# A change to a kernel

A Trainium2 kernel in raw Bass. Each change is traced through the code before it is run; then its result is given, and at the end why.

## The inputs

The reference program's inputs, by name, type and shape:

~~~text
x: float32 [3125, 512]
src: int32 [50000]
dst: int32 [50000]
edge_weight: float32 [50000]
L0_gnn_W_self: float32 [512, 512]
L0_gnn_b_self: float32 [512]
L0_gnn_W_neigh: float32 [512, 512]
L0_gnn_gamma: float32 [512]
L0_gnn_beta: float32 [512]
L0_gnn_alpha: float32 []
L1_gnn_weight: float32 [512, 512]
L1_gnn_bias: float32 [512]
L2_gnn_W_self1: float32 [512, 512]
L2_gnn_W_neigh1: float32 [512, 512]
L2_gnn_b1: float32 [512]
L2_gnn_W_self2: float32 [512, 512]
L2_gnn_W_neigh2: float32 [512, 512]
L2_gnn_b2: float32 [512]
L3_gnn_Wq: float32 [512, 512]
L3_gnn_Wk: float32 [512, 512]
L3_gnn_Wv: float32 [512, 512]
L3_gnn_Wo: float32 [512, 512]
L3_gnn_ln1_g: float32 [512]
L3_gnn_ln1_b: float32 [512]
L3_gnn_ln2_g: float32 [512]
L3_gnn_ln2_b: float32 [512]
L3_gnn_W1: float32 [512, 128]
L3_gnn_b1: float32 [128]
L3_gnn_W2: float32 [128, 512]
L3_gnn_b2: float32 [512]
~~~

## The kernel

This version passes the check below. Parts that the changes do not touch are left out, as marked.

~~~python
from contextlib import ExitStack
import numpy as np
import concourse.bass as bass
from concourse import mybir
ALU = mybir.AluOpType
ACT = mybir.ActivationFunctionType
AX = mybir.AxisListType
F32 = mybir.dt.float32
I32 = mybir.dt.int32
P = 128
N = 3125
E = 50000
D = 512
KD = D // P
H = 8
DK = D // H
DFF = 128
NT = -(-N // P)
TILES = NT + 1
LAST = N - (NT - 1) * P
ROWS = TILES * P
GROUP = 16
GROUPS = -(-(E + NT * (P - 1)) // P // GROUP) + (1 if (E + NT * (P - 1)) // P % GROUP == 0 else 0)
CHUNKS = GROUPS * GROUP
HALVES = GROUPS // 2
NAT = -(-E // (P * 56)) * 56
SPARE = 2
PITCH = CHUNKS + SPARE
# ... lines 29 to 34 stand in the diff
assert CHUNKS == 416 and TILES == GROUPS and GROUPS % 2 == 0 and NAT == 392
class Chain:
    def __init__(self, eng, sem):
        self.eng, self.sem, self.count, self.loop = eng, sem, 0, 0
    def then(self, ins):
        ins.then_inc(self.sem, 1)
        self.count += 1
        self.eng.wait_ge(self.sem, self.loop + self.count)
# ... lines 43 to 48 left out
    def enter(self, i, steps):
        self.loop, self.steps, self.first = i * steps, steps, self.count
    def leave(self, times):
        assert self.count - self.first == self.steps, (self.count - self.first, self.steps)
        self.count = self.first + self.steps * times
        self.loop = 0
def over_groups(eng, body):
    with eng.Fori(0, HALVES - 1) as i:
        body(i, False)
    body(HALVES - 1, True)
def regs(nc, eng, row, at, n, top):
    return nc.values_load_multi_w_load_instructions(
        row[0:1, bass.ds(at, n)], engines=(eng.engine,), min_val=0, max_val=top,
        skip_runtime_bounds_check_because="worked out on the chip within these bounds")[1]
def build(nc, x, edges, src_nat, dst_nat, w_nat, l0_ws, l0_bs, l0_wn, l0_g, l0_b, l0_alpha,
          l1_w, l1_b, l2_ws1, l2_wn1, l2_b1, l2_ws2, l2_wn2, l2_b2,
          wq, wk, wv, wo, ln1_g, ln1_b, ln2_g, ln2_b, w1, b1, w2, b2, out):
    with ExitStack() as ctx:
        def sb(name, shape, dt=F32):
            return ctx.enter_context(nc.sbuf_tensor(name, shape, dt))
        def sem(name):
            return ctx.enter_context(nc.semaphore(name))
# ... lines 71 to 76 left out
        X = sb("X", [P, TILES, D])
        ACC = sb("ACC", [P, TILES, D])
        R = sb("R", [P, TILES, D])
        G = sb("G", [P, RING, D])
        WA = sb("WA", [P, KD, D])
        WB = sb("WB", [P, KD, D])
        OHX = sb("OHX", [P, OH_RING + 2, P])
        iota = sb("iota", [P, P])
        ident = sb("ident", [P, P])
        VEC = sb("VEC", [P, 2, D])
        XT = sb("XT", [P, KD, P])
        XS = sb("XS", [P, D])
        rec = sb("rec", [P, CHUNKS, 2], I32)
        tile_d = sb("tile_d", [P, CHUNKS], I32)
# ... lines 91 to 93 left out
        small = sb("small", [P, 48])
# ... lines 95 to 97 left out
        alpha = small[:, 30:31]
        ones = small[:, 31:32]
        eps = small[:, 28:29]
        stat = [small[:, 0:12], small[:, 12:24]]
        recf = rec[:, :, :].bitcast(F32)
        accf = ACC[:, :, :].rearrange("p t d -> p (t d)")
        rf = R[:, :, :].rearrange("p t d -> p (t d)")
        count = rf[:, 13000:13032]
        XN = [G[:, 0, :], G[:, 1, :]]
        XTW = [G[:, 2 + i, :].rearrange("p (k n) -> p k n", k=KD) for i in range(2)]
        Y = [G[:, 4, :], G[:, 5, :]]
        T1 = [G[:, 6, :], XS[:, :]]
        T2 = [G[:, 7, :], XT[:, :, :].rearrange("p k n -> p (k n)")]
        OH = [OHX[:, i, :] for i in range(OH_RING)]
# ... lines 112 to 115 left out
        blank = accf[:, NT * NAT:NT * NAT + PITCH * 4]
        tiles_s = accf[:, NT * NAT + PITCH * 4:NT * NAT + PITCH * 4 + CHUNKS].bitcast(I32)
        t128 = VEC[:, 1, 0:CHUNKS]
        vec = [rf[:, 3328 + n * D:3328 + (n + 1) * D] for n in range(5)]
        AN, XTA, T1A, T2A = ([G[:, 2 * n + h, :] for h in range(2)] for n in range(4))
        XP, XTB, XB, TB = ([rf[:, 5888 + (2 * n + h) * D:5888 + (2 * n + h + 1) * D] for h in range(2)]
# ... lines 122 to 127 stand in the diff
        psR = [bank[0], bank[1], bank[4], bank[5]]
        psT, psS = bank[2], bank[3]
        psTP = bank[2:4]
        psY = bank[4:6]
        psD, psQ = bank[6], bank[7]
        s_const = sem("s_const")
# ... lines 134 to 153 left out
        g_landed = [sem(f"g_landed{i}") for i in range(RING)]
# ... lines 155 to 180 left out
        v_out = [sem("v_out0"), sem("v_out1")]
        a_tp = sem("a_tp")
        a_oht = sem("a_oht")
        a_q = sem("a_q")
        a_mul = sem("a_mul")
        s_tick, s_tick2 = sem("s_tick"), sem("s_tick2")
# ... lines 187 to 201 stand in the diff
        fa_turned = sem("fa_turned")
        fa_copied = sem("fa_copied")
        fa_out = sem("fa_out")
        fa_normed = sem("fa_normed")
        fa_scaled = sem("fa_scaled")
        fa_beside = sem("fa_beside")
# ... lines 208 to 220 left out
        def across(v):
            return v.rearrange("(a n) -> a n", a=1).broadcast_to([P, v.shape[0]])
        @block.sync
        def _(sp):
            sp.dma_start(rf[:, 0:NAT].bitcast(I32), dst_nat).then_inc(s_nat, 16)
            sp.dma_start(rf[:, NAT:2 * NAT].bitcast(I32), src_nat).then_inc(s_nat, 16)
            sp.dma_start(rf[:, 2 * NAT:3 * NAT], w_nat).then_inc(s_nat, 16)
# ... lines 228 to 234 left out
            sp.dma_start(X[0:LAST, NT - 1, :], x[(NT - 1) * P:N, :]).then_inc(s_x, 16)
            sp.dma_start(WB[:, :, :], wrows(l0_ws)).then_inc(s_w["ws0"], 16)
            sp.dma_start(VEC[:, 0, :], across(l0_bs)).then_inc(s_v["sum0"], 16)
            sp.dma_start(alpha, l0_alpha.broadcast_to([P, 1])).then_inc(s_v["sum0"], 16)
            sp.wait_ge(s_rows, 1)
            with sp.Fori(0, HALVES) as i:
                for half in range(2):
                    g = 2 * i + half
                    off = regs(nc, sp, row2, g * GROUP, GROUP, E)
                    for j in range(GROUP):
                        if j == 0:
                            sp.wait_ge(s_rec[half], i * 16 * GROUP)
                        sp.dma_start(rec[:, bass.ds(g * GROUP + j, 1), :],
                                     edges[bass.ds(off[j], P), :].unsqueeze(1)).then_inc(s_rec[half], 16)
# ... lines 249 to 257 left out
            sp.dma_start(rf[:, 0:CHUNKS * 4].rearrange("p (c f) -> p c f", f=4),
# ... lines 259 to 276 left out
            sp.dma_start(WA[:, :, :], wrows(wo)).then_inc(s_w["wo"], 16)
            with sp.Fori(0, HALVES) as i:
                for half in range(2):
                    t = 2 * i + half
                    sp.wait_ge(v_staged, t + 1)
                    sp.dma_start(vtable[bass.ds(t * P, P), :], VEC[:, half, :]).then_inc(v_out[half], 16)
# ... lines 283 to 289 stand in the diff
            with sp.Fori(0, NT - 1) as t:
                sp.wait_ge(f_out, t + 1)
                sp.dma_start(out[bass.ds(t * P, P), :].unsqueeze(1), X[:, bass.ds(t, 1), :]).then_inc(s_out, 16)
            sp.wait_ge(f_out, NT)
            sp.dma_start(out[(NT - 1) * P:N, :], X[0:LAST, NT - 1, :]).then_inc(s_out, 16)
            sp.wait_ge(s_out, 16 * NT)
        @block.gpsimd
        def _(pool):
            chain = Chain(pool, pool_chain)
            pool.memset(X[:, NT - 1:TILES, :], 0.0).then_inc(s_const, 1)
# ... lines 300 to 302 left out
            chain.then(pool.memset(empty[:, :, 1:2], float(NT * P)))
            pool.sem_inc(s_blank, 1)
            chain.then(pool.memset(ident[:, :], 0.0))
            pool.affine_select(out=ident[:, :], in_=ident[:, :], compare_op=ALU.not_equal, fill=1.0,
                               base=0, pattern=[[-1, P]], channel_multiplier=1).then_inc(s_const, 1)
            pool.iota(iota[:, :], pattern=[[1, P]], base=0, channel_multiplier=0,
                      allow_small_or_imprecise_dtypes=True).then_inc(s_const, 1)
            pool.memset(eps, EPS)
            pool.memset(ones, 1.0).then_inc(s_const, 1)
            pool.memset(OHX[:, 0, :], 1.0).then_inc(s_const, 1)
            chain.then(pool.memset(OHX[:, 1, :], 0.0))
            pool.affine_select(out=OHX[:, 1, :], in_=OHX[:, 1, :], compare_op=ALU.is_ge, fill=1.0,
                               base=0, pattern=[[-1, P]], channel_multiplier=1).then_inc(s_const, 1)
            def gathers(q, rows, idx):
                base = q * CHUNKS
                with pool.Fori(0, HALVES) as i:
                    for half in range(2):
                        g = 2 * i + half
                        if q == 0:
                            pool.wait_ge(s_rec[half], (i + 1) * 16 * GROUP)
                            at = bass.ds(g * GROUP, GROUP)
                            pool.tensor_copy(recf[:, at, 1], rec[:, at, 1]).then_inc(s_float, 1)
# ... lines 325 to 333 left out
                        pool.wait_ge(s_stage, q * GROUPS + g + 1)
                        for j in range(GROUP):
                            pool.wait_ge(g_free, base + g * GROUP + j + 1)
                            pool.sem_inc(s_tick, 1)
                            pool.indirect_dma_start(
                                out=G[:, j % RING, :], out_offset=None, in_=rows,
                                in_offset=bass.IndirectOffsetOnAxis(ap=stage_idx[:, half, j:j + 1], axis=0))\
                                .then_inc(g_landed[j % RING], 16)
                            if q == 0 and j % 2:
                                if j == 1:
                                    pool.wait_ge(s_scat_in, 2 * g + 2)
                                    pool.sem_inc(s_tick, 1)
# ... lines 346 to 349 left out
            def table_ready(m):
                for half in range(2):
                    pool.wait_ge(tab[half], 16 * HALVES * (m + 1))
                if m:
                    pool.wait_ge(d_done, m)
            def clear(m):
                for i in range(HALVES):
                    pool.wait_ge(acc_read, (m - 1) * HALVES + i + 1)
                    pool.memset(ACC[:, 2 * i:2 * i + 2, :], 0.0).then_inc(cleared, 1)
            def by_dst(g):
                return rec[:, bass.ds(g * GROUP, GROUP), 0]
# ... lines 361 to 364 left out
            rest = range(SCAT * GROUPS, NAT)
            for n, c in enumerate(rest):
                scatter(nrec[:, c, :], npos[:, c:c + 1], c % 2)
                if (n + 1) % (len(rest) // HALVES) == 0 and (n + 1) // (len(rest) // HALVES) <= HALVES:
                    i = (n + 1) // (len(rest) // HALVES) - 1
                    pool.wait_ge(acc_read, i + 1)
                    pool.memset(ACC[:, 2 * i:2 * i + 2, :], 0.0).then_inc(cleared, 1)
            idx_s = rf[:, CHUNKS * 4:CHUNKS * 5].bitcast(I32)
            table_ready(1)
            pool.wait_ge(s_srcidx, 1)
            gathers(1, table[1], lambda g: idx_s[:, bass.ds(g * GROUP, GROUP)])
# ... lines 376 to 379 left out
            table_ready(3)
            gathers(3, table[3], by_dst)
            table_ready(4)
            gathers(4, table[4], by_dst)
            pool.wait_ge(m_in, 5)
            for i in range(HALVES):
# ... lines 386 to 392 stand in the diff
                    for h in range(2):
                        pool.wait_ge(fb_normed, 2 * b + h + 1)
                        chain.lag(pool.tensor_tensor(TB[h], TB[h], vec[2], ALU.mult))
                    chain.settle()
                    for h in range(2):
                        pool.tensor_tensor(TB[h], TB[h], vec[3], ALU.add).then_inc(fb_scaled, 1)
                if a is not None:
                    for h in range(2):
                        pool.wait_ge(fa_normed, 2 * a + h + 1)
                        chain.lag(pool.tensor_tensor(T2A[h], T2A[h], vec[0], ALU.mult))
# ... lines 403 to 405 left out
                    for h in range(2):
                        pool.wait_ge(fa_scaled, 2 * a + h + 1)
                        pool.sem_inc(s_tick, 1)
# ... lines 409 to 411 left out
            with pool.Fori(1, HALVES) as i:
                chain.enter(i - 1, 4)
                rounds(i, i - 1)
                chain.leave(HALVES - 1)
            rounds(None, HALVES - 1)
        @block.scalar
        def _(act):
# ... lines 419 to 430 left out
            def products(m, i, queries):
                for h in range(2):
                    t = 2 * i + h
                    act.wait_ge(y_done, 2 + m * TILES + t + 1)
                    act.wait_ge(tab[h], (m * HALVES + i) * 16)
# ... lines 436 to 438 left out
                    act.activation(Y[h], psY[h][:, :], ACT.Copy).then_inc(y_copied, 1)
                for h in range(2):
                    t = 2 * i + h
                    act.wait_ge(y_copied, 2 + m * TILES + t + 1)
                    act.dma_start(table[m][bass.ds(t * P, P), :], Y[h]).then_inc(tab[h], 16)
            def dense(m, lns, keep=None, queries=False):
                def step(i, before):
# ... lines 446 to 466 left out
            def beside(q, source, values=False):
                k = SELF[q]
                with act.Fori(0, HALVES) as i:
                    for half in range(2):
# ... lines 471 to 479 left out
                        act.activation(XT[:, :, :].rearrange("p k n -> p (k n)"), psT[:, :], ACT.Copy)\
                            .then_inc(xt_ready, 1)
                        if q == 4:
# ... lines 483 to 485 left out
                            act.activation(VEC[:, half, :], psS[:, :], ACT.Copy).then_inc(v_staged, 1)
                        if q == 0:
                            act.wait_ge(part_ready, t + 1)
                            act.activation(VEC[:, 1, bass.ds(t * GROUP, GROUP)], bank[6 + half][:, 0:GROUP],
                                           ACT.Copy).then_inc(part_copied, 1)
            def scores(i, half, chunks):
                for j in chunks:
                    a = (2 * i + half) * GROUP + j
                    act.wait_ge(a_tp, OH_RING + a + 1)
                    act.wait_ge(a_q, a + 1)
                    act.activation(OHT[j % 2], psY[j % 2][:, 0:P], ACT.Copy).then_inc(a_oht, 1)
# ... lines 497 to 500 left out
            beside(0, X)
            dense(1, 2, keep=X)
            dense(2, 1, keep=X)
            beside(2, X)
            dense(3, 0, keep=R)
# ... lines 506 to 552 stand in the diff
                for h in range(HV, H):
                    slot = G[:, j % RING, h * DK:(h + 1) * DK]
                    last = act.activation(slot, slot, ACT.Copy, scale=rf[:, bass.ds((g * GROUP + j) * H + h, 1)])
                last.then_inc(c_mul2, 1)
            for j in range(4):
                weighted(0, j)
            def values(i, end):
                for half in range(2):
# ... lines 561 to 564 left out
                    act.wait_ge(part_ready, GROUPS + g + 1)
                    act.activation(zparts[:, bass.ds(g * GROUP * H, GROUP * H)], bank[6 + half][:, 0:GROUP * H],
                                   ACT.Copy).then_inc(part_copied, 1)
# ... lines 568 to 571 left out
            def rounds(a, b, n):
                if a is not None:
                    for h in range(2):
                        act.wait_ge(fa_turned, 2 * a + h + 1)
                        act.activation(XTA[h].rearrange("p k n -> p (k n)"), psTP[h][:, :], ACT.Copy)\
                            .then_inc(fa_copied, 1)
                for part in ([b] if b is not None else []) + ([a] if a is not None else []) + \
# ... lines 579 to 582 left out
                if a is not None:
                    for h in range(2):
                        act.wait_ge(fb_turned, 2 * a + h + 1)
                        act.activation(XTB[h].rearrange("p k n -> p (k n)"), psA[h][:, :], ACT.Copy)\
                            .then_inc(fb_copied, 1)
            rounds(0, None, 0)
            with act.Fori(1, HALVES) as i:
                rounds(i, i - 1, 6 * i - 4)
            rounds(None, HALVES - 1, 6 * HALVES - 4)
        @block.tensor
        def _(pe):
            pe.sem_inc(g_free, RING)
# ... lines 595 to 611 stand in the diff
                for w in weights:
                    pe.wait_ge(s_w[w], 16)
                with pe.Fori(*pairs) as i:
                    for h in range(2):
                        tc = m * TILES + 2 * i + h
                        pe.wait_ge(xn_ready, tc + 1)
                        pe.wait_ge(xt2_ready, tc + 1)
                        for k in range(KD):
                            last = pe.transpose(psTP[h][:, k * P:(k + 1) * P],
                                                XN[h][:, k * P:(k + 1) * P], ident[:, :])
                        last.then_inc(tp2_done, 1)
                    for h in range(2):
# ... lines 624 to 630 left out
                        for k in range(KD):
                            last = pe.matmul(psY[h][:, :], XTW[h][:, k, :], W[:, k, :],
# ... lines 633 to 646 left out
            def sums(q, weights=None):
# ... lines 648 to 650 left out
                with pe.Fori(0, HALVES) as i:
                    for half in range(2):
                        g = 2 * i + half
                        if q == 0 or q == 5:
                            pe.wait_ge(part_copied, (GROUPS if q == 5 else 0) + g + 1)
                        for j in range(GROUP):
# ... lines 657 to 659 left out
                            if q == 0:
                                mm = pe.matmul(bank[6 + half][:, j:j + 1], OH[j % OH_RING], ones,
                                               start=True, stop=True)
                            if q == 5:
                                mm = pe.matmul(bank[6 + half][:, j * H:(j + 1) * H], OH[j % OH_RING],
# ... lines 665 to 667 left out
                            else:
                                pe.wait_ge(g_landed[j % RING],
                                           16 * (q * CHUNKS // RING + g * (GROUP // RING) + j // RING + 1))
                            if (q == 0 or q == 5) and j == GROUP - 1:
                                mm.then_inc(part_ready, 1)
# ... lines 673 to 695 left out
            def turn(g, j):
# ... lines 697 to 699 left out
                pe.transpose(psY[j % 2][:, 0:P], OH[j % OH_RING], ident[:, :]).then_inc(a_tp, 1)
            def scores(i, end):
                for half in range(2):
                    g = 2 * i + half
                    tiles = regs(nc, pe, tile_d, g * GROUP, GROUP, TILES - 1)
                    for j in range(GROUP):
# ... lines 706 to 709 left out
                        pe.wait_ge(a_mul, a + 1)
                        pe.matmul(psA[j % 2][:, :].unsqueeze(1), OHT[j % 2], R[:, bass.ds(tiles[j], 1), :],
                                  start=True, stop=True).then_inc(a_q, 1)
                        if j == 3:
                            beside_turn(3 * TILES + g)
                        if j == 11:
                            pe.wait_ge(v_staged, g)
                            pe.wait_ge(xt_ready, 3 * TILES + g + 1)
                            for k in range(KD):
                                mm = pe.matmul(psS[:, :], XT[:, k, :], WB[:, k, :],
                                               start=(k == 0), stop=(k == KD - 1))
# ... lines 721 to 777 stand in the diff
            def rounds(a, b):
                if a is not None:
                    for h in range(2):
                        pe.wait_ge(fa_in, 2 * a + h + 1)
                        for k in range(KD):
                            last = pe.transpose(psTP[h][:, k * P:(k + 1) * P], AN[h][:, k * P:(k + 1) * P],
                                                ident[:, :])
# ... lines 785 to 789 left out
                if a is not None:
                    for h in range(2):
                        pe.wait_ge(fa_copied, 2 * a + h + 1)
                        for k in range(KD):
                            last = pe.matmul(psY[h][:, :], XTA[h][:, k, :], WA[:, k, :],
                                             start=(k == 0), stop=(k == KD - 1))
                        last.then_inc(fa_out, 1)
                    for h in range(2):
                        pe.wait_ge(fa_scaled, 2 * a + h + 1)
                        for k in range(KD):
                            last = pe.transpose(psA[h][:, k * P:(k + 1) * P], XP[h][:, k * P:(k + 1) * P],
                                                ident[:, :])
# ... lines 802 to 813 left out
        def _(dve):
# ... lines 815 to 830 left out
            start, cnt, full_f, chunk0, first, step_ = (tmp(32) for _ in range(6))
# ... lines 832 to 853 left out
            dve.tensor_reduce(count[:, 0:NT], pre, AX.X, ALU.add).then_inc(s_cnt, 1)
# ... lines 855 to 871 left out
            dve.sem_inc(s_rows, 1)
# ... lines 873 to 881 left out
            dve.tensor_copy(count[:, 0:NT].unsqueeze(2), pre[:, :, NAT - 1:NAT]).then_inc(s_cnt, 1)
# ... lines 883 to 914 left out
            dve.sem_inc(s_prep, 1)
            def onehot(q, g, j, key, weight=None):
# ... lines 917 to 920 left out
                else:
                    dve.wait_ge(g_free, RING - OH_RING + n + 1)
# ... lines 923 to 925 left out
                dve.tensor_scalar(OH[j % OH_RING], iota[:, :], *args).then_inc(oh_ready, 1)
            def weighted(g, j):
                dve.wait_ge(g_landed[j % RING],
                            16 * (5 * CHUNKS // RING + g * (GROUP // RING) + j // RING + 1))
                slot = G[:, j % RING, 0:HV * DK].rearrange("p (h k) -> p h k", h=HV)
                dve.tensor_tensor(slot, slot, rf[:, bass.ds((g * GROUP + j) * H, HV)].unsqueeze(2)
                                  .broadcast_to([P, HV, DK]), ALU.mult).then_inc(c_mul, 1)
            def sums(q, key, weight=None, bias=None, row=None):
# ... lines 934 to 938 left out
                else:
                    dve.wait_ge(cleared, HALVES * (q if q < 4 else 4))
# ... lines 941 to 945 left out
                def groups(i, end):
                    for half in range(2):
# ... lines 948 to 950 left out
                        for j in range(GROUP):
# ... lines 952 to 956 left out
                            dve.wait_ge(g_free, RING + n + 1)
                            dve.wait_ge(acc_done, 4 + n - past)
                            slot = ACC[:, bass.ds(tiles[j], 1), :]
                            dve.tensor_tensor(slot, slot, psR[j % 4][:, :].unsqueeze(1), ALU.add)\
                                .then_inc(acc_done, 1)
                            if q in SELF and j == 14:
                                s = SELF[q] * TILES + g
                                dve.wait_ge(self_done, s + 1)
                                dve.tensor_tensor(R[:, bass.ds(g, 1), :], psS[:, :].unsqueeze(1),
                                                  bias.unsqueeze(1), ALU.add).then_inc(self_used, 1)
# ... lines 967 to 972 left out
                dve.sem_inc(agg_done, 1)
            def degrees():
                dve.wait_ge(part_copied, 2 + GROUPS)
# ... lines 976 to 987 left out
            def stats(at, of=T1):
# ... lines 989 to 991 left out
                for h in range(2):
                    dve.sem_inc(s_tick2, 1)
                    dve.bn_aggr(stat[h][:, 6:8], stat[h][:, 0:6]).then_inc(var_ready, 1)
                for h in range(2):
                    dve.wait_ge(std_ready, at + h + 1)
# ... lines 997 to 999 left out
            def dense(m, steps, per, vectors, body):
# ... lines 1001 to 1010 left out
                dve.sem_inc(d_done, 1)
# ... lines 1012 to 1024 left out
            def layer0(t, at, m):
                mean_and_self(t)
                stats(at)
                dve.sem_inc(acc_read, 1)
# ... lines 1029 to 1049 left out
            dve.sem_inc(s_srcidx, 1)
            sums(1, lambda c: src_rec[:, bass.ds(c, 1), 0], weight=lambda c: src_rec[:, bass.ds(c, 1), 2],
                 row=row2)
            def layer1(t, at, m):
                for h in range(2):
                    lag(dve.tensor_tensor(t1[h], tile_of(ACC, t + h), VEC[:, 0, :].unsqueeze(1), ALU.add))
                for h in range(2):
                    lag(dve.tensor_tensor(t1[h], tile_of(X, t + h), t1[h], ALU.add))
                stats(at)
                dve.sem_inc(acc_read, 1)
# ... lines 1060 to 1064 left out
            sums(2, by_dst, bias=VEC[:, 1, :], row=tile_d)
            def layer2a(t, at, m):
# ... lines 1067 to 1071 left out
                dve.sem_inc(acc_read, 1)
            dense(3, 2, 0, None, layer2a)
            dve.wait_ge(s_v["l2b"], 16)
            sums(3, by_dst, bias=VEC[:, 0, :], row=tile_d)
            def layer2b(t, at, m):
                mean_and_self(t)
                for h in range(2):
                    lag(dve.scalar_tensor_tensor(t1[h], t1[h], 0.0, tile_of(X, t + h), ALU.max, ALU.add))
                stats(at)
                for h in range(2):
                    free(h, m, t)
                    chain.settle()
# ... lines 1084 to 1089 stand in the diff
                for half in range(2):
                    g = 2 * i + half
                    for j in range(GROUP):
                        a = g * GROUP + j
                        if not (end and half == 1 and j + 3 >= GROUP):
                            onehot(4, g, j + 3, by_dst)
                        dve.wait_ge(g_landed[j % RING],
                                    16 * (4 * CHUNKS // RING + g * (GROUP // RING) + j // RING + 1))
                        dve.wait_ge(a_q, 2 + a + 1)
                        dve.tensor_tensor(G[:, j % RING, :], G[:, j % RING, :], psA[j % 2][:, :], ALU.mult)\
                            .then_inc(a_mul, 1)
                        dve.wait_ge(a_mul, 2 + a + 1)
                        dve.tensor_reduce(raw[:, bass.ds(a, 1), :].rearrange("p a h -> p (a h)"),
                                          G[:, j % RING, :].rearrange("p (h k) -> p h k", h=H), AX.X, ALU.add)\
# ... lines 1104 to 1181 stand in the diff
            zp = zparts.rearrange("p (c h) -> p c h", h=H)
            total = rf[:, 0:CHUNKS * H].rearrange("p (c h) -> p c h", h=H)
            same = XS[:, 0:CHUNKS]
            dve.wait_ge(part_copied, 2 + 2 * GROUPS)
            dve.memset(same[:, CHUNKS - 1:CHUNKS], 0.0)
            then(dve.tensor_tensor(same[:, 0:CHUNKS - 1], tile_d[:, 1:CHUNKS], tile_d[:, 0:CHUNKS - 1], ALU.is_equal))
            for h in range(H):
                last = dve.tensor_tensor_scan(total[:, ::-1, h], same[:, ::-1], zp[:, ::-1, h], 0.0,
                                              ALU.mult, ALU.add)
            then(last)
            firsts = regs(nc, dve, chunk0_i, 0, TILES, CHUNKS - 1)
            for t in range(TILES):
                last = dve.tensor_copy(z[:, t:t + 1, :], total[:, bass.ds(firsts[t], 1), :])
# ... lines 1195 to 1198 left out
            def rounds(a, b, n):
                n = lns[0] + n
                if a is not None:
                    for h in range(2):
                        t = 2 * a + h
                        dve.tensor_tensor(AN[h].rearrange("p (h k) -> p h k", h=H),
                                          ACC[:, bass.ds(t, 1), :].rearrange("p a (h k) -> p (a h) k", h=H),
                                          rf[:, bass.ds(t * H + 9984, H)].unsqueeze(2).broadcast_to([P, H, DK]),
                                          ALU.mult).then_inc(fa_in, 1)
# ... lines 1208 to 1233 left out
                if b is not None:
# ... lines 1235 to 1241 left out
                    for h in range(2):
                        normed(h, tile_of(X, 2 * b + h), [v.unsqueeze(1) for v in TB]).then_inc(f_out, 1)
# ... lines 1244 to 1250 left out
def kernel(**inputs):
# ... lines 1252 to 1256 left out
    src, dst, w = get["src"], get["dst"], get["edge_weight"]
# ... lines 1258 to 1290 left out
~~~

## The check

Each version is built for the chip and then run in the instruction-level simulator with its race detector on. The run must end, and the outputs must be finite and agree with the reference within bounds. A version can fail by a data race, a semaphore race, a deadlock, NaN or inf, wrong values, a read of memory that it has not written, or a refusal by the build. The simulator fills memory that was never written with NaN and refuses most reads of bytes that still belong to an earlier tile.

## Change 1, to the kernel above

~~~diff
--- before.py
+++ after.py
@@ -29,6 +29,7 @@
 SCAT = 8
 RING = 8
 OH_RING = 4
+BATCHES = -(-GROUPS // 4)
 HV = 5
 EPS = 1e-5
 FAR = 1e30
@@ -122,6 +123,17 @@
                            for n in range(4))
         XTA, XTB = ([v.rearrange("p (k n) -> p k n", k=KD) for v in b] for b in (XTA, XTB))
         HID = [OHX[:, h, :] for h in range(2)]
+        kt, et = rf[:, 6656:9984], rf[:, 3328:6656]
+        scratch = rf[:, 9984:13312]
+        batches = [(a, min(4, GROUPS - a)) for a in range(0, GROUPS, 4)]
+        key8, ep = accf[:, 3328:6656], accf[:, 6656:9984]
+        def scan_order(v):
+            return v.rearrange("p (j g h) -> p j g h", g=GROUPS, h=H)
+        def turn_order(v):
+            return v.rearrange("p (g j h) -> p j g h", g=GROUPS, h=H)
+        cols = small[:, 32:37]
+        carry = small[:, 38:40]
+        carried = G[0:1, 3, 0:2 * P]
         zparts = rf[:, 6656:9984]
         bank = [ctx.enter_context(nc.psum_tensor(f"bank{i}", [P, D], F32)) for i in range(8)]
         psA = bank[0:2]
@@ -187,15 +199,7 @@
         m_in = sem("m_in")
         m_tp = sem("m_tp")
         m_cp = sem("m_cp")
-        b_oh = sem("b_oh")
-        b_mm = sem("b_mm")
-        b_cp = sem("b_cp")
-        p_oh = sem("p_oh")
-        p_tp = sem("p_tp")
-        p_oht = sem("p_oht")
-        p_mm = sem("p_mm")
-        p_sub = sem("p_sub")
-        p_exp = sem("p_exp")
+        m_rows = sem("m_rows")
         c_mul = sem("c_mul")
         c_mul2 = sem("c_mul2")
         fa_in = sem("fa_in")
@@ -283,7 +287,7 @@
             sp.wait_ge(self_done, 4 * TILES)
             sp.dma_start(WB[:, 0, :].rearrange("p (k n) -> p k n", k=KD), wrows(w1)).then_inc(s_w["ffn"], 16)
             sp.dma_start(WB[:, 1, :], w2).then_inc(s_w["ffn"], 16)
-            sp.wait_ge(p_mm, 4 + CHUNKS // 4)
+            sp.wait_ge(m_cp, 4 * BATCHES)
             for n, v in enumerate((ln1_g, ln1_b, ln2_g, ln2_b, b2)):
                 sp.dma_start(rf[:, 3328 + n * D:3328 + (n + 1) * D], across(v)).then_inc(s_v["last"], 16)
             sp.dma_start(small[:, 29:30], b1.rearrange("(n a) -> n a", a=1)).then_inc(s_v["last"], 16)
@@ -386,7 +390,6 @@
                 pool.memset(ACC[:, 2 * i:2 * i + 2, :], 0.0).then_inc(cleared, 1)
             for half in range(2):
                 pool.wait_ge(v_out[half], 16 * HALVES)
-            pool.wait_ge(p_mm, 4 + CHUNKS // 4)
             gathers(5, vtable, by_dst)
             def rounds(a, b):
                 if b is not None:
@@ -506,47 +509,22 @@
             beside(3, R)
             dense(4, 1, keep=X, queries=True)
             beside(4, X)
-            kt, et = rf[:, 6656:9984], rf[:, 3328:6656]
-            batches = [(a, min(4, GROUPS - a)) for a in range(0, GROUPS, 4)]
             n = 0
             for dst in (kt, et):
                 for a, m in batches:
                     act.wait_ge(m_tp, n + 1)
                     act.activation(dst[:, a * P:(a + m) * P], bank[n % 2][:, 0:m * P], ACT.Copy).then_inc(m_cp, 1)
                     n += 1
-            em9 = accf[:, 6656:6656 + CHUNKS * 9].rearrange("p (c f) -> p c f", f=9)
-            last = accf[:, 10400:10400 + CHUNKS]
-            for what in range(2):
-                for a, m in batches:
-                    act.wait_ge(m_tp, n + 1)
-                    src = bank[n % 2][:, 0:m * P].rearrange("p (c h) -> p c h", h=H)
-                    if what == 0:
-                        dst = last[:, a * GROUP:(a + m) * GROUP].unsqueeze(2)
-                        act.activation(dst, src[:, :, 0:1], ACT.Copy).then_inc(m_cp, 1)
-                    else:
-                        act.activation(em9[:, a * GROUP:(a + m) * GROUP, 0:H], src, ACT.Copy).then_inc(m_cp, 1)
-                    n += 1
-            mb9 = accf[:, 0:CHUNKS * 9].rearrange("p (c f) -> p c f", f=9)
-            with act.Fori(0, HALVES) as i:
-                for half in range(2):
-                    g = 2 * i + half
-                    act.wait_ge(b_mm, RING + (g + 1) * 4)
-                    act.activation(mb9[:, bass.ds(g * GROUP, GROUP), :],
-                                   psY[half][:, 0:GROUP * 9].rearrange("p (c f) -> p c f", f=9), ACT.Copy)\
-                        .then_inc(b_cp, 1)
-            ep = rf[:, 0:CHUNKS * H]
-            with act.Fori(0, HALVES) as i:
-                for b in range(8):
-                    n = i * 8 + b
-                    act.wait_ge(p_tp, 4 + n + 1)
-                    act.wait_ge(p_mm, n + 1)
-                    act.activation(G[:, 4 + b % 4, :], bank[b % 2][:, :], ACT.Copy).then_inc(p_oht, 1)
-                for half in range(2):
-                    g = 2 * i + half
-                    act.wait_ge(p_sub, 2 + g + 1)
-                    part = ep[:, bass.ds(g * GROUP * H, GROUP * H)]
-                    act.activation(part, part, ACT.Exp).then_inc(p_exp, 1)
-            act.wait_ge(p_exp, GROUPS)
+            act.wait_ge(m_in, 6)
+            for a, m in batches:
+                act.activation(et[:, a * P:(a + m) * P], et[:, a * P:(a + m) * P], ACT.Exp).then_inc(m_cp, 1)
+            for a, m in batches:
+                act.wait_ge(m_tp, n + 1)
+                act.activation(scan_order(rf[:, 0:CHUNKS * H])[:, :, a:a + m, :],
+                               bank[n % 2][:, 0:m * P].rearrange("p (g j h) -> p j g h", g=m, h=H), ACT.Copy)\
+                    .then_inc(m_cp, 1)
+                n += 1
+            act.wait_ge(m_cp, 4 * BATCHES)
             def weighted(g, j):
                 act.wait_ge(g_landed[j % RING],
                             16 * (5 * CHUNKS // RING + g * (GROUP // RING) + j // RING + 1))
@@ -595,17 +573,11 @@
             pe.sem_inc(y_done, 2)
             pe.sem_inc(a_q, 2)
             pe.sem_inc(a_tp, OH_RING)
-            pe.sem_inc(b_mm, RING)
-            pe.sem_inc(p_tp, 4)
-            pe.sem_inc(p_mm, 4)
             pe.sem_inc(xt2_ready, 2)
             pe.sem_inc(y_copied, 2)
             pe.sem_inc(acc_done, 4)
             pe.sem_inc(a_oht, 2)
             pe.sem_inc(a_mul, 2)
-            pe.sem_inc(b_cp, 2)
-            pe.sem_inc(p_oht, 2)
-            pe.sem_inc(p_sub, 2)
             pe.sem_inc(part_copied, 2)
             pe.wait_ge(s_const, 6)
             def dense(m, *weights, queries=False, W=WA, pairs=(0, HALVES)):
@@ -721,57 +693,35 @@
                             mm.then_inc(self_done, 1)
             turn(0, 0)
             over_groups(pe, scores)
-            batches = [(a, min(4, GROUPS - a)) for a in range(0, GROUPS, 4)]
-            key8, ep = accf[:, 3328:6656], rf[:, 0:3328]
-            run = rf[:, 6656:9984]
             n = 0
-            for step, src in enumerate((key8, ep, key8, run)):
-                pe.wait_ge(m_in, (1, 2, 3, 4)[step])
+            def turns(src, a, m):
+                for b in range(m):
+                    last = pe.transpose(bank[n % 2][:, b * P:(b + 1) * P], src[:, (a + b) * P:(a + b + 1) * P],
+                                        ident[:, :])
+                last.then_inc(m_tp, 1)
+            pe.wait_ge(a_mul, 2 + CHUNKS)
+            for step, src in enumerate((key8, ep)):
+                pe.wait_ge(m_in, step + 1)
                 for a, m in batches:
                     if n >= 2:
                         pe.wait_ge(m_cp, n - 1)
-                    for b in range(m):
-                        last = pe.transpose(bank[n % 2][:, b * P:(b + 1) * P],
-                                            src[:, (a + b) * P:(a + b + 1) * P], ident[:, :])
-                    last.then_inc(m_tp, 1)
+                    turns(src, a, m)
                     n += 1
-            em9 = accf[:, 6656:6656 + CHUNKS * 9]
-            pe.wait_ge(m_cp, 4 * len(batches))
-            with pe.Fori(0, HALVES) as i:
-                for b in range(8):
-                    n = i * 8 + b
-                    pe.wait_ge(b_oh, n + 1)
-                    if b % 4 == 0:
-                        pe.wait_ge(b_cp, 2 * i + b // 4 + 1)
-                    for k in range(4):
-                        j = b % 4 * 4 + k
-                        mm = pe.matmul(psY[b // 4][:, j * 9:(j + 1) * 9], G[:, b, k * P:(k + 1) * P],
-                                       em9[:, bass.ds((n * 4 + k) * 9, 9)], start=True, stop=True)
-                    mm.then_inc(b_mm, 1)
-            mx = rf[:, 3328:6656]
-            pe.wait_ge(m_in, 5)
-            def turn4(i, b):
-                pe.wait_ge(p_oh, i * 8 + b + 1)
-                pe.wait_ge(p_oht, i * 8 + b + 1)
-                for k in range(4):
-                    last = pe.transpose(bank[b % 2][:, k * P:(k + 1) * P], G[:, b % 4, k * P:(k + 1) * P],
-                                        ident[:, :])
-                last.then_inc(p_tp, 1)
-            with pe.Fori(0, HALVES) as i:
-                turn4(i, 0)
-                for b in range(8):
-                    n = i * 8 + b
-                    if b < 7:
-                        turn4(i, b + 1)
-                    pe.wait_ge(p_oht, 2 + n + 1)
-                    if b % 4 == 0:
-                        pe.wait_ge(p_sub, 2 * i + b // 4 + 1)
-                    for k in range(4):
-                        j = b % 4 * 4 + k
-                        mm = pe.matmul(psY[b // 4][:, j * H:(j + 1) * H], G[:, 4 + b % 4, k * P:(k + 1) * P],
-                                       mx[:, bass.ds((n * 4 + k) * H, H)], start=True, stop=True)
-                    mm.then_inc(p_mm, 1)
-            pe.wait_ge(p_exp, GROUPS)
+            pe.wait_ge(m_in, 3)
+            pe.wait_ge(m_cp, 2 * BATCHES)
+            for k in range(4):
+                pe.matmul(bank[0][0:1, k * P:(k + 1) * P], cols[:, k:k + 1], ident[:, :], start=True, stop=True)
+            pe.matmul(bank[1][0:1, 0:P], cols[:, 4:5], ident[:, :], start=True, stop=True).then_inc(m_rows, 1)
+            pe.wait_ge(m_in, 4)
+            pe.matmul(psT[:, 0:1], carried[:, 0:P], ones[0:1, :], start=True, stop=True)
+            pe.matmul(psT[:, 1:2], carried[:, P:2 * P], ones[0:1, :], start=True, stop=True).then_inc(m_rows, 1)
+            for k, (a, m) in enumerate(batches):
+                pe.wait_ge(m_cp, 2 * BATCHES + k + 1)
+                if k >= 2:
+                    pe.wait_ge(m_cp, 3 * BATCHES + k - 1)
+                turns(et, a, m)
+                n += 1
+            pe.wait_ge(m_cp, 4 * BATCHES)
             sums(5)
             pe.wait_ge(s_w["wo"], 16)
             pe.wait_ge(s_w["ffn"], 32)
@@ -1084,6 +1034,17 @@
                     normed(h, XN[h]).then_inc(xn_ready, 1)
             dense(4, 8, 1, None, layer2b)
             raw = accf[:, 0:CHUNKS * H].rearrange("p (c h) -> p c h", h=H)
+            okay, target = accf[:, 9984:9984 + CHUNKS], accf[:, 10400:10400 + CHUNKS]
+            keys = recf[:, :, 1]
+            then(dve.tensor_copy(target, tile_d[:, :]))
+            then(dve.scalar_tensor_tensor(target, target, float(P), keys, ALU.mult, ALU.add))
+            then(dve.tensor_scalar(okay, keys, 0.0, None, ALU.is_ge))
+            then(dve.scalar_tensor_tensor(okay, keys, float(P), okay, ALU.is_lt, ALU.mult))
+            then(dve.tensor_scalar(okay, okay, 1.0, FAR, ALU.subtract, ALU.mult))
+            by_block = lambda v: v.rearrange("p (j g) -> p j g", g=GROUPS).unsqueeze(3)\
+                .broadcast_to([P, GROUP, GROUPS, H])
+            then(dve.tensor_copy(turn_order(key8), by_block(target)))
+            dve.sem_inc(m_in, 1)
             for j in range(3):
                 onehot(4, 0, j, by_dst)
             def scores(i, end):
@@ -1104,78 +1065,54 @@
                             .then_inc(g_free, 1)
             over_groups(dve, scores)
             dve.wait_ge(g_free, RING + 5 * CHUNKS)
-            key8 = accf[:, 3328:6656].rearrange("p (c h) -> p c h", h=H)
-            em9 = accf[:, 6656:6656 + CHUNKS * 9].rearrange("p (c f) -> p c f", f=9)
-            last_key = accf[:, 10400:10400 + CHUNKS]
-            far = accf[:, 10816:10816 + CHUNKS + 1]
-            okay = accf[:, 11240:11240 + CHUNKS]
-            ep = rf[:, 0:3328].rearrange("p (c h) -> p c h", h=H)
-            keys = recf[:, :, 1:2]
-            then(dve.tensor_copy(key8, keys.broadcast_to([P, CHUNKS, H])))
+            dve.wait_ge(a_q, 2 + CHUNKS)
+            then(dve.tensor_tensor(turn_order(ep), scan_order(accf[:, 0:CHUNKS * H]), by_block(okay), ALU.add))
             dve.sem_inc(m_in, 1)
-            then(dve.tensor_scalar(okay.unsqueeze(2), keys, 0.0, None, ALU.is_ge))
-            then(dve.scalar_tensor_tensor(okay.unsqueeze(2), keys, float(P), okay.unsqueeze(2), ALU.is_lt, ALU.mult))
-            then(dve.tensor_scalar(okay, okay, 1.0, FAR, ALU.subtract, ALU.mult))
-            dve.wait_ge(a_q, 2 + CHUNKS)
-            then(dve.tensor_tensor(ep, raw, okay.unsqueeze(2).broadcast_to([P, CHUNKS, H]), ALU.add))
+            L = CHUNKS * H
+            gate = accf[:, 0:L + 1]
+            dve.memset(gate[:, 0:1], 0.0)
+            dve.memset(gate[:, L:L + 1], 0.0)
+            dve.wait_ge(m_cp, BATCHES)
+            then(dve.tensor_tensor(gate[:, 1:L], kt[:, 1:L], kt[:, 0:L - 1], ALU.is_equal))
+            then(dve.tensor_scalar(gate[:, 1:L], gate[:, 1:L], 1.0, FAR, ALU.subtract, ALU.mult))
+            dve.tensor_copy(cols[:, 0:1], kt[:, 0:1])
+            dve.tensor_copy(cols[:, 1:2], kt[:, L - 1:L])
+            dve.tensor_reduce(cols[:, 3:4], gate[:, 1:L], AX.X, ALU.min)
+            dve.wait_ge(m_cp, 2 * BATCHES)
+            then(dve.tensor_tensor_scan(scratch, gate[:, 0:L], et, -FAR, ALU.add, ALU.max))
+            then(dve.tensor_copy(cols[:, 2:3], scratch[:, L - 1:L]))
+            then(dve.tensor_tensor_scan(scratch[:, ::-1], gate[:, L:0:-1], et[:, ::-1], -FAR, ALU.add, ALU.max))
+            then(dve.tensor_copy(cols[:, 4:5], scratch[:, 0:1]))
             dve.sem_inc(m_in, 1)
-            nb = len(range(0, GROUPS, 4))
-            dve.wait_ge(m_cp, nb)
-            kt = rf[:, 6656:9984].rearrange("p (g s) -> p g s", s=P)
-            et = rf[:, 3328:6656]
-            gate = rf[:, 9984:13312].rearrange("p (g s) -> p g s", s=P)
-            lk = accf[:, 3328:6656].rearrange("p (g s) -> p g s", s=P)
-            dve.memset(gate[:, :, 0:1], 0.0)
-            then(dve.tensor_tensor(gate[:, :, 1:P], kt[:, :, 1:P], kt[:, :, 0:P - 1], ALU.is_equal))
-            dve.memset(lk[:, :, P - 1:P], 1.0)
-            then(dve.tensor_scalar(lk[:, :, 0:P - 1], gate[:, :, 1:P], -1.0, 1.0, ALU.mult, ALU.add))
-            then(dve.scalar_tensor_tensor(lk, kt, 1.0, lk, ALU.add, ALU.mult))
-            then(dve.tensor_scalar(lk, lk, -1.0, None, ALU.add))
-            dve.sem_inc(m_in, 1)
-            then(dve.tensor_scalar(gate, gate, 1.0, FAR, ALU.subtract, ALU.mult))
-            dve.wait_ge(m_cp, 2 * nb)
-            then(dve.tensor_tensor_scan(rf[:, 6656:9984], rf[:, 9984:13312], et, -FAR, ALU.add, ALU.max))
-            then(dve.memset(em9[:, :, H:H + 1], 1.0))
-            dve.sem_inc(m_in, 1)
-            dve.wait_ge(m_cp, 4 * nb)
-            def onehot4(slot, key, c):
-                return dve.tensor_tensor(G[:, slot, :].rearrange("p (c k) -> p c k", c=4),
-                                         iota[:, :].unsqueeze(1).broadcast_to([P, 4, P]),
-                                         key[:, bass.ds(c, 4)].unsqueeze(2).broadcast_to([P, 4, P]), ALU.is_equal)
-            with dve.Fori(0, HALVES) as i:
-                for b in range(8):
-                    n = i * 8 + b
-                    dve.wait_ge(b_mm, n + 1)
-                    onehot4(b, last_key, n * 4).then_inc(b_oh, 1)
-            dve.wait_ge(b_cp, 2 + GROUPS)
-            mb9 = accf[:, 0:CHUNKS * 9].rearrange("p (c f) -> p c f", f=9)
-            mx = rf[:, 3328:6656].rearrange("p (c h) -> p c h", h=H)
-            my = accf[:, 6656:9984].rearrange("p (c h) -> p c h", h=H)
-            then(dve.tensor_scalar(mb9[:, :, H:H + 1], mb9[:, :, H:H + 1], 1.0, FAR, ALU.subtract, ALU.mult))
-            dve.tensor_tensor(mx, mb9[:, :, 0:H], mb9[:, :, H:H + 1].broadcast_to([P, CHUNKS, H]), ALU.add)
-            dve.memset(far[:, 0:1], 0.0)
-            dve.memset(far[:, CHUNKS:CHUNKS + 1], 0.0)
-            then(dve.tensor_tensor(far[:, 1:CHUNKS], tile_d[:, 1:CHUNKS], tile_d[:, 0:CHUNKS - 1], ALU.is_equal))
-            then(dve.tensor_scalar(far, far, 1.0, FAR, ALU.subtract, ALU.mult))
+            rows, first, link = G[0:1, 0, :], G[0:1, 1, 0:P], G[0:1, 1, P:2 * P]
+            step = [G[0:1, 2, k * P:(k + 1) * P] for k in range(4)]
+            then(dve.memset(G[0:1, 2, :], -FAR))
+            dve.wait_ge(m_rows, 1)
+            dve.tensor_copy(rows, bank[0][0:1, :])
+            then(dve.tensor_copy(first, bank[1][0:1, 0:P]))
+            then(dve.tensor_tensor(link[:, H:P], rows[:, H:P], rows[:, P:2 * P - H], ALU.is_equal))
+            then(dve.tensor_scalar(link[:, H:P], link[:, H:P], 1.0, FAR, ALU.subtract, ALU.mult))
+            dve.tensor_tensor(step[0][:, H:P], rows[:, 3 * P:4 * P - H], link[:, H:P], ALU.add)
+            dve.tensor_tensor(step[1][:, H:P], rows[:, 2 * P:3 * P - H], link[:, H:P], ALU.add)
+            dve.tensor_tensor(step[2][:, 0:P - H], rows[:, 3 * P + H:4 * P], link[:, H:P], ALU.add)
+            then(dve.tensor_tensor(step[3][:, 0:P - H], first[:, H:P], link[:, H:P], ALU.add))
             for h in range(H):
-                last = dve.tensor_tensor_scan(my[:, :, h], far[:, 0:CHUNKS], mx[:, :, h], -FAR, ALU.add, ALU.max)
-            then(last)
-            for h in range(H):
-                last = dve.tensor_tensor_scan(mx[:, ::-1, h], far[:, CHUNKS:0:-1], my[:, ::-1, h], -FAR,
+                at = lambda v: v.rearrange("p (j h) -> p j h", h=H)[:, :, h]
+                back = lambda v: v.rearrange("p (j h) -> p j h", h=H)[:, ::-1, h]
+                dve.tensor_tensor_scan(at(carried[:, 0:P]), at(step[0]), at(step[1]), -FAR, ALU.add, ALU.max)
+                last = dve.tensor_tensor_scan(back(carried[:, P:2 * P]), back(step[2]), back(step[3]), -FAR,
                                               ALU.add, ALU.max)
             then(last)
             dve.sem_inc(m_in, 1)
-            with dve.Fori(0, HALVES) as i:
-                for b in range(8):
-                    n = i * 8 + b
-                    dve.wait_ge(p_tp, n + 1)
-                    onehot4(b % 4, recf[:, :, 1], n * 4).then_inc(p_oh, 1)
-                for half in range(2):
-                    g = 2 * i + half
-                    dve.wait_ge(p_mm, 4 + (g + 1) * 4)
-                    part = rf[:, bass.ds(g * GROUP * H, GROUP * H)]
-                    dve.tensor_tensor(part, part, psY[half][:, 0:GROUP * H], ALU.subtract).then_inc(p_sub, 1)
-            dve.wait_ge(p_exp, GROUPS)
+            dve.wait_ge(m_rows, 2)
+            then(dve.tensor_copy(carry, psT[:, 0:2]))
+            then(dve.tensor_tensor_scan(scratch, gate[:, 0:L], et, carry[:, 0:1], ALU.add, ALU.max))
+            then(dve.tensor_tensor_scan(kt[:, ::-1], gate[:, L:0:-1], scratch[:, ::-1], carry[:, 1:2],
+                                        ALU.add, ALU.max))
+            dve.sem_inc(m_in, 1)
+            then(dve.tensor_tensor(et, et, kt, ALU.subtract))
+            dve.sem_inc(m_in, 1)
+            dve.wait_ge(m_cp, 4 * BATCHES)
             sums(5, by_dst, row=tile_d)
             z = rf[:, 9984:9984 + TILES * H].rearrange("p (t h) -> p t h", h=H)
             zf = rf[:, 9984:9984 + TILES * H]
~~~

### Trace

1. The diff, hunk by hunk.
- Constant: `BATCHES = -(-GROUPS // 4)`, which is 7 for 26 groups.
- Views: `kt`, `et`, `scratch` in R; `key8`, `ep` in ACC; `cols`, `carry` in `small`; `carried` in G slot 3; two index orders.
- Semaphores: `b_*` and `p_*` go and `m_rows` arrives.
- Sync queue: the wait before the last loads becomes `m_cp` at 28.
- Pool: the `p_mm` wait before `gathers(5, ...)` goes.
- Scalar: copies to `kt`/`et`, Exp on `et`, copies back into `rf[:, 0:3328]`.
- Tensor: seed increments go; transposes in banks 0 and 1, row matmuls, two matmuls into `psT`.
- Vector, before scores: `target`, `okay`, `key8`.
- Vector, after scores: `ep`, `gate`, scans, the carry across partitions, the subtraction.

2. Batches and `m_cp`. Groups 0 to 25 in fours give six batches of 4 and one of 2, so 7. Scalar increments `m_cp` 7 times for `kt`, 7 for `et`, 7 for Exp and 7 for the copies back: 28 = `4 * BATCHES`. Every end wait is met. `m_tp` gets 7 + 7 + 7 = 21, and the last Scalar wait is `n + 1` = 21.

3. `m_in`. Vector increments it after `key8` (1), `ep` (2), `cols` (3), `carried` (4), the second backward scan (5) and the subtraction (6). Tensor waits for 1, 2, 3, 4; Pool for 5; Scalar for 6. `m_rows` gets 1 and 2, and Vector waits for both. Is there a cycle? Vector at `m_rows` 1 needs Tensor, which needs `m_in` 3, already given. Vector at `m_cp` 28 needs Scalar, which needs `m_in` 6, given before. No deadlock.

4. Index orders. `by_block` reads chunk `c = 26*j + g`, and `turn_order` puts it at `128*g + 8*j + h`. After the transpose of block g, partition `8*j + h` holds chunk `26*j + g` at columns `128*g` onwards. One partition therefore runs through 26 successive chunks, 3328 edges. The carry links partition `8*j + h` to `8*(j+1) + h`, which matches the shift by H in `rows[:, P:2 * P - H]`. The copy back through `scan_order` lands at `c*8 + h`. The patterns have three free dims, which fits the three 3-D patterns that the Trainium skill page on DVE scalar operands names for `s3s3d3_tt`.

5. Banks 0 and 1 at the start of the transposes. They are `psA`, read by Vector's multiply in scores. Tensor has `pe.wait_ge(a_mul, 2 + CHUNKS)`, reached only when the last multiply has finished. From n = 2, `m_cp >= n - 1` frees the bank. The row matmuls follow `m_cp` 14. The third set of turns follows `m_in` 4, after Vector has copied `rows` and `first`. These accesses are ordered.

6. G slots 0 to 3 against the gathers. After scores `g_free` stands at 8 + 2080, so slots 0 to 7 are open to query 5 as far as `g_free` goes, and the `p_mm` wait is gone. Can a gather land on `rows` or `carried`? Pool first passes `pool.wait_ge(m_in, 5)`. Vector reaches 5 only after `dve.wait_ge(m_rows, 2)`, which is after Tensor read `carried`. The removed wait is covered.

7. R regions. `kt` and `et` lie in R, which the score matmuls read as their moving operand. Scalar writes them after `m_tp`, raised by a transpose behind those matmuls; per the Trainium skill's TensorE page matmuls start and complete in program order, and a PE transpose is a matmul with transpose mode on. `scratch` is written after `m_cp` 14. The final loads into `rf[:, 3328:...]` wait for `m_cp` 28, after the last transpose of `et`. These are ordered.

8. ACC regions in columns. `raw` takes 0 to 3327, `key8` 3328 to 6655, `ep` 6656 to 9983, `okay` 9984 to 10399, `target` 10400 to 10815. ACC has 26 * 512 = 13312 columns. Now `gate = accf[:, 0:L + 1]` with `L = CHUNKS * H` = 3328, so it covers columns 0 to 3328. Column 3328 is `key8[:, 0:1]`. Are Tensor's reads of `key8` over when Vector writes that column?

9. The write: `dve.memset(gate[:, L:L + 1], 0.0)`. It stands before `dve.wait_ge(m_cp, BATCHES)`. Vector's waits before it are `g_free` at `RING + 5*CHUNKS`, `a_q` at `2 + CHUNKS`, and its own chain. `g_free` at that count comes from Vector's own last reduce. The last `a_q` comes from the last score matmul, which Tensor issues before the key transposes.

10. The read: with step = 0 and a = 0, `turns(src, a, m)` transposes `key8[:, 0:128]`, columns 3328 to 3455, into bank 0. Tensor waits first for `a_mul` at 418 and `m_in` at 1. `m_in` 1 was given before scores began, and `a_mul` 418 comes from the last multiply, before the last reduce. From then on Tensor and Vector run free of each other: Vector does the reduce, the `ep` addition and the two memsets, while Tensor transposes block 0.

11. Could a later edge order the pair? `m_in` 2 is raised before the memset, but Tensor's first batch does not wait for it and it points the wrong way. The edge from transpose to Vector runs through `m_tp`, Scalar's copy and `m_cp`; Vector takes it only at `m_cp >= 7`, one line after the memset. Neither order is enforced. The reduce and the 3328-element addition may usually let the transpose finish first, but a usual timing is not an order. If the memset came first, the keys of chunks 0 in column 3328 on all partitions (block 0, j = 0, h = 0) would read as 0.

12. The rest of `gate`. Column 0 belongs to `raw`, and the `ep` addition that reads it has been waited for by `then`. `gate[:, 1:L]` stays within columns 1 to 3327 and is written after `m_cp` 7. Pool's clear of ACC follows `m_in` 5, when the last `gate` scan is finished and `ep` was read before `m_cp` 14. Only column 3328 is exposed.

13. Operand legality. The row matmuls take `cols[:, k:k + 1]` as stationary and `ident` as moving, giving one partition by 128 columns, inside a bank. The `psT` matmuls take one partition of `carried` and `ones[0:1, :]`. Each uses `start=True` on columns not accumulated again, so a cleared bit harms nothing. Whether other lines use `small` columns 32 to 39 lies in omitted lines. `link[:, 0:H]` is never read, and `step` is filled with `-FAR` first. No refusal or unwritten read shows.

14. Weighing. Counts, banks, G slots and R are ordered, and the segmented scan is consistent. One fault stands on every schedule: a one-column write by Vector into `key8` with no order against Tensor's transpose of the same column. Wrong values would need the unlucky timing; the missing order is there regardless. The forecast is a data race on ACC column 3328.

Verdict before the run: it fails with a data race (chance of passing: 6 in 100).

### Result

The version failed with a data race.

~~~text
RaceCondition: Single-core race (core 0)
WRITE(ACC) without proper synchronization with prior op READ(ACC) which is PE instruction #4892, but this WRITE is only synchronized with PE instructions through #4891.
Prior Instruction I-7588 :  PE Matmult wait:S[m_in]>=1 out=[dt.float32@bank0_set:[[512, 128], [1, 128]]] in=[dt.float32@ident_set:[[128, 128], [1, 128]], dt.float32@ACC_set+3328:[[13312, 128], [1, 128]]] start_tensor_calc=True stop_tensor_calc=True is_transpose=True tile_size=(128, 128) tile_position=(0, 0) 
Current Instruction I-15767 : DVE Memset out=[dt.float32@ACC_set+3328:[[13312, 128], [1, 1]]] mode=Const constant=0 
~~~

## Trying a fix

Step 11 found this fault. The WRITE at `ACC_set+3328` is `dve.memset(gate[:, L:L + 1], 0.0)`; the READ, PE #4892 with `S[m_in]>=1`, is the first `key8` transpose. Vector is ordered only through #4891. The memset must follow `dve.wait_ge(m_cp, BATCHES)`.

~~~diff
--- before.py
+++ after.py
@@ -1072,6 +1072,6 @@
             gate = accf[:, 0:L + 1]
             dve.memset(gate[:, 0:1], 0.0)
+            dve.wait_ge(m_cp, BATCHES)
             dve.memset(gate[:, L:L + 1], 0.0)
-            dve.wait_ge(m_cp, BATCHES)
             then(dve.tensor_tensor(gate[:, 1:L], kt[:, 1:L], kt[:, 0:L - 1], ALU.is_equal))
             then(dve.tensor_scalar(gate[:, 1:L], gate[:, 1:L], 1.0, FAR, ALU.subtract, ALU.mult))
~~~

At `m_cp` 7 Scalar has copied every `key8` batch, so all transposes reading ACC columns 3328 to 6655 are complete before the memset. The following `then` calls still put the memset before the first backward scan. No count changes and no wait becomes circular, since Scalar reaches 7 after `m_in` 1 alone. The main risk is a second fault in the rewritten scan or in left-out uses of `small`, which the first error may have hidden. Chance of passing: 82 in 100.

The patched version passed the check.

The run confirms that the ordered memset clears the report and that no second fault shows in the simulator; the patched version was not run on a chip. The forecast's "after `m_in` 1 alone" is false: Tensor also waits at `pe.wait_ge(a_mul, 2 + CHUNKS)`, which Vector's multiplies meet earlier. The patch cures the fault and gives up only the memset's overlap with the transposes. Moving `key8`, `ep`, `okay` and `target` all one column further along should also do, since `gate` would then keep column 3328 to itself; moving `key8` alone would push its last column onto the first column of `ep`.

## Why change 1 failed

The rule comes from the message: a write must be synchronized with an earlier operation's read of the same bytes. Before the change, `far` had ACC columns 10816 to 11232 to itself, its boundary columns included, and the old `lk` went over the key columns only after `dve.wait_ge(m_cp, nb)`.

A chip is exposed: the Trainium skill's architecture page calls unsynced concurrent access to the same memory a real hazard.

The trace in hindsight. Steps 8 to 11 decided it: the extra column of `gate`, the memset standing before the `m_cp` wait, and no edge from the first key transpose back to Vector. The counts recompute: 28 for `m_cp`, 21 for `m_tp`, 418 for `a_mul`, 2088 for `g_free`. Step 13 left `small` columns 32 to 39 to omitted lines; the patched version leaves `cols` and `carry` in place and passes, so the check has no objection to them. Its pass also supports steps 5 to 7 on the banks, G slots and R in the simulator.

To carry over. When a scratch view packed beside others gains a boundary element, such as `L + 1` columns, compute its last column against the neighbour's first. Where they overlap, check that the boundary write is ordered after every earlier read or write of the shared column through the neighbour.
